# A change to a kernel

A Trainium2 kernel in raw Bass. Each change is traced through the code before it is run; then its result is given, and at the end why.

## The inputs

From the reference program:

~~~python
kernel_name = 'mk_xattn_ffn_d1_seqx_r2_58cb96'
~~~

The reference program's inputs, by name, type and shape:

~~~text
x: float32 [2, 2048, 512]
ctx_768: float32 [2, 77, 384]
L0_xattn_Wq: float32 [512, 512]
L0_xattn_bq: float32 [512]
L0_xattn_Wk: float32 [384, 512]
L0_xattn_bk: float32 [512]
L0_xattn_Wv: float32 [384, 512]
L0_xattn_bv: float32 [512]
L0_xattn_Wo: float32 [512, 512]
L0_xattn_bo: float32 [512]
L0_ffn_U1: float32 [512, 128]
L0_ffn_V1: float32 [128, 2048]
L0_ffn_b1: float32 [2048]
L0_ffn_U2: float32 [2048, 128]
L0_ffn_V2: float32 [128, 512]
L0_ffn_b2: float32 [512]
~~~

## The kernel

This version passes the check below. Parts that the changes do not touch are left out, as marked.

~~~python
import concourse.bass as bass
from concourse import mybir
from contextlib import ExitStack
F32 = mybir.dt.float32
F32R = mybir.dt.float32r
ALU = mybir.AluOpType
ACT = mybir.ActivationFunctionType
AX = mybir.AxisListType
P = 128
B, S, D = 2, 2048, 512
KV, CKV = 77, 384
H = 16
DH = D // H
GH = P // DH
G = H // GH
GW = GH * KV
HKV = H * KV
NCH = -(-HKV // P)
KD = D // P
KC = CKV // P
R, FF = 128, 2048
NFF = FF // P
EPS = 1e-5
CLAMP = 10000.0
SCALE = DH ** -0.5
PAIRS = [(c, g) for g in range(G) for c in range(NCH) if c * P < (g + 1) * GW and (c + 1) * P > g * GW]
NP = len(PAIRS)
TA = 256
NA = B * S // TA
TPB = S // P
TB = 512
UB = TB // P
NB = B * S // TB
def num(j, b, d=0):
    return 2 * j + (b + d)
def there(total, j, b, d):
    return not isinstance(j, int) or 0 <= 2 * j + b + d < total
def shift(j, b, d):
    return j + (b + d) // 2, (b + d) % 2
def is_block(n, j, b):
    return isinstance(j, int) and 2 * j + b == n
def until(eng, sem, value):
    if not isinstance(value, int) or value > 0:
        eng.wait_ge(sem, value)
def pairs(eng, total, body):
    head = 2 if total > 8 else 1
    for j in range(head):
        body(j)
    with eng.Fori(head, total // 2 - 1) as j:
        body(j)
    body(total // 2 - 1)
    body(total // 2)
def xattn_ffn(nc, x, ctx, wq, bq, wk, bk, wv, bv, wo, bo, u1, v1, b1, u2, v2, b2, out):
    x_t = x.rearrange("b (t p) d -> (b t) p d", p=P)
    y_dram = nc.dram_tensor("y_between", [B * S, D], F32).ap()
# ... lines 56 to 59 left out
    with stack:
        def sb(name, shape, dt=F32):
            return stack.enter_context(nc.sbuf_tensor(name, shape, dt))
        def sem(name):
            return stack.enter_context(nc.semaphore(name))
        wqo_r = sb("wqo_r", [P, 2 * 2 * KD * D], F32R)
        wq_r = wqo_r[:, 0:2 * KD * D].rearrange("p (h k n) -> p h k n", h=2, k=KD)
        wo_r = wqo_r[:, 2 * KD * D:].rearrange("p (h k n) -> p h k n", h=2, k=KD)
# ... lines 68 to 70 left out
        vblk = vb_t[:, :].rearrange("p (b h c n) -> p b h c n", b=B, h=2, c=NP)
# ... lines 72 to 89 left out
        ss = sb("ss", [P, 4 * NCH * P])
        sc = ss[:, :].rearrange("p (s w) -> p s w", s=4)
# ... lines 92 to 95 left out
        wv_f = ss[:, KD * D:KD * D + KC * D].rearrange("p (k n) -> p k n", k=KC)
        ctx_f = ss[0:KV, (KD + KC) * D:(KD + KC) * D + B * CKV].rearrange("p (b c) -> p b c", b=B)
        wo_f = xb
        vpl_f = fw[:, 0:B * NP * P].rearrange("p (b c n) -> p b c n", b=B, c=NP)
        wk_f = fw[:, B * NP * P:B * NP * P + KC * D].rearrange("p (k n) -> p k n", k=KC)
        once = sb("once", [P, KC * B * KV + G * B * KV + B * D])
        ctxt_f = once[:, 0:KC * B * KV].rearrange("p (k b w) -> p k b w", k=KC, b=B)
        kt_f = once[:, KC * B * KV:(KC + G) * B * KV].rearrange("p (g b w) -> p g b w", g=G, b=B)
        v_f = once[0:KV, (KC + G) * B * KV:].rearrange("p (b d) -> p b d", b=B)
# ... lines 105 to 111 left out
        bias_row = sb("bias_row", [P, D])
# ... lines 113 to 115 left out
        ident = sb("ident", [P, P])
# ... lines 117 to 128 left out
        bank = [stack.enter_context(nc.psum_tensor(f"bank{i}", [P, 512], F32)) for i in range(4, 8)]
        ps_s = stack.enter_context(nc.psum_tensor("ps_s", [P, 4, 512], F32))
        B4, B5, B6, B7 = bank
# ... lines 132 to 138 left out
        in_bias, in_bv, in_bo, in_b2, bias_turned = (sem(n) for n in ("in_bias", "in_bv", "in_bo", "in_b2", "bias_turned"))
        in_ffn, v_placed = sem("in_ffn"), sem("v_placed")
        const_ready, zeroed = sem("const_ready"), sem("zeroed")
        ctx_turned, ctx_copied, k_full, v_full, k_copied, v_copied = (
            sem(n) for n in ("ctx_turned", "ctx_copied", "k_full", "v_full", "k_copied", "v_copied"))
        wq_hi, wq_lo, wq_lo_pool, wo_hi, wo_lo, kb_hi, kb_lo, vb_hi, vb_lo, pad_zero, bias_ready = (
            sem(n) for n in ("wq_hi", "wq_lo", "wq_lo_pool", "wo_hi", "wo_lo", "kb_hi", "kb_lo", "vb_hi", "vb_lo",
                             "pad_zero", "bias_ready"))
# ... lines 147 to 152 left out
        pt_full, pt_hi, pt_lo, pv_full, ot_hi, ot_lo, o_full, xb_done, y_done = (
            sem(n) for n in ("pt_full", "pt_hi", "pt_lo", "pv_full", "ot_hi", "ot_lo", "o_full",
                             "xb_done", "y_done"))
# ... lines 156 to 166 left out
        PASSES = ((0, 0), (0, 1), (1, 0))
        def tile_row(j, b, u):
            return 2 * j + (b * TPB + u)
        def v_pieces(h):
            r, end = h * KV, (h + 1) * KV
            while r < end:
                c = r // P
                n = min(end, (c + 1) * P) - r
                yield PAIRS.index((c, h // GH)), r % P, r - h * KV, n
                r += n
        N_PIECES = sum(len(list(v_pieces(h))) for h in range(H))
        block = stack.enter_context(nc.Block())
        def k_heads(b, part):
            for i in range(GH):
                p0 = i * DH
                yield (kblk[p0:p0 + DH, b, part, :, i * KV:(i + 1) * KV], kt_f[p0:p0 + DH, :, b, :])
        wq_half = lambda w, half: w[:, :, half * D // 2:(half + 1) * D // 2]
        TURNS, DOWNS = (4, 6, 8, 10), (5, 7, 9, 11)
        @block.sync
        def _(sp):
            def held(value):
                return value if isinstance(value, int) else sp.snap(value)
            def load_x(j, b):
                jj, bb = j, b
                for u in range(2):
                    k = 2 * bb + u
                    row = held(tile_row(jj, bb, u))
                    until(sp, z_done, 2 * (2 * jj + bb - 2) + u + 1)
                    sp.dma_start(xa[:, k, :], x_t[row, :, :]).then_inc(in_x[k], 16)
# ... lines 196 to 201 left out
            load_x(0, 1)
            sp.dma_start(wv_f, wv.rearrange("(k p) n -> p k n", p=P)).then_inc(in_wv, 16)
            sp.dma_start(wo_f, wo.rearrange("(k p) n -> p k n", p=P)).then_inc(in_wo, 16)
            load_x(1, 0)
            load_x(1, 1)
            sp.wait_ge(v_copied, 2)
            sp.wait_ge(zeroed, 2)
            for h in range(H):
                for c, p0, kv0, n in v_pieces(h):
                    d0 = (h % GH) * DH
                    sp.dma_start(vpl_f[p0:p0 + n, :, c, d0:d0 + DH],
                                 v_f[kv0:kv0 + n, :, h * DH:(h + 1) * DH]).then_inc(v_placed, 16)
            def load_ffn():
                sp.wait_ge(vb_lo, B)
                sp.wait_ge(k_full, 1)
                sp.dma_start(v1_f, v1).then_inc(in_ffn, 16)
                sp.dma_start(u2_f, u2.rearrange("(k p) n -> p k n", p=P)).then_inc(in_ffn, 16)
                sp.dma_start(u1_f, u1.rearrange("(k p) n -> p k n", p=P)).then_inc(in_ffn, 16)
                sp.dma_start(v2_f, v2).then_inc(in_ffn, 16)
            def load_y(j, b):
                at, used = held(j + b * (S // TB)), held(UB * (2 * j + b - 1))
                until(sp, z2_done, used)
                until(sp, yb_done, used)
                sp.dma_start(ya[b], y_b[at, :, :, :]).then_inc(in_y[b], 16)
            def body(j):
                for b in range(2):
                    if is_block(0, j, b):
                        sp.wait_ge(wo_lo, 1)
                    if is_block(3, j, b):
                        load_ffn()
                    if there(NA, j, b, 3) and not is_block(0, j, b):
                        load_x(*shift(j, b, 3))
                    if there(NA, j, b, -2):
                        for u in range(2):
                            k = 2 * b + u
                            row = held(tile_row(j - 1, b, u))
                            sp.wait_ge(y_done, 2 * num(j, b, -2) + u + 1)
                            sp.dma_start(y_t[row, :, :], xb[:, k, :]).then_inc(y_out[k], 16)
                    if is_block(NA - 2, j, b):
                        for k in range(2):
                            sp.wait_ge(y_out[k], 16 * (TB // TA))
                        sp.wait_ge(z_done, 2 * NA)
                        load_y(0, 0)
                    if is_block(NA, j, b):
                        for k in range(2, 4):
                            sp.wait_ge(y_out[k], 16 * (TB // TA))
                        sp.wait_ge(ffn_lo[1], 1)
                        load_y(0, 1)
                    if there(NA, j, b, 0):
                        for u in range(2):
                            k = 2 * b + u
                            row = held(tile_row(j, b, u))
                            until(sp, y_out[k], 16 * j)
                            sp.dma_start(xb[:, k, :], x_t[row, :, :]).then_inc(in_xb[k], 16)
# ... lines 256 to 258 left out
            def body2(j):
                for b in range(2):
                    if there(NB, j, b, 2):
                        load_y(j + 1, b)
                    if there(NB, j, b, -1):
                        jj, bb = shift(j, b, -1)
                        for t in range(UB):
                            row = held(UB * jj + (bb * TPB + t))
                            sp.wait_ge(o2_done, UB * num(j, b, -1) + t + 1)
                            sp.dma_start(out_t[row, :, :], yb[bb][:, t, :])\
                              .then_inc(outs[bb], 16)
            pairs(sp, NB, body2)
            for b in range(2):
                sp.wait_ge(outs[b], 16 * UB * (NB // 2))
        @block.gpsimd
        def _(pool):
            pool.memset(ident[:, :], 0.0).then_inc(const_ready, 1)
            pool.memset(mhalf[:, :], -0.5).then_inc(const_ready, 1)
            pool.memset(eps_c[:, :], EPS).then_inc(const_ready, 1)
# ... lines 278 to 280 left out
            def rstd_of(j, b):
                n = 2 * j + b
                pool.wait_ge(mv_done, 2 * n + 2)
                until(pool, z_done, 2 * n - 2)
                pool.tensor_tensor(var_e[:, 2 * b:2 * b + 2], mv[:, 2 * b:2 * b + 2, 1], eps_c[:, 0:2],
                                   ALU.add).then_inc(var_done, 1)
                pool.wait_ge(var_done, n + 1)
                pool.tensor_tensor(rstd[:, 2 * b:2 * b + 2], var_e[:, 2 * b:2 * b + 2], mhalf[:, 0:2],
                                   ALU.pow).then_inc(rstd_done, 1)
            pool.memset(kb_t[:, :].bitcast(F32), 0.0).then_inc(zeroed, 1)
            rstd_of(0, 0)
            pool.memset(vpl_f, 0.0).then_inc(zeroed, 1)
            pool.wait_ge(wq_hi, 2)
            pool.tensor_tensor(wq_half(wq_r[:, 1, :, :], 1), wq_half(wq_f, 1),
                               wq_half(wq_r[:, 0, :, :], 1).bitcast(F32), ALU.subtract).then_inc(wq_lo_pool, 1)
            rstd_of(0, 1)
            rstd_of(1, 0)
            def heads(t, k):
                return t[:, k, 0:HKV].rearrange("p (h w) -> p h w", h=H)
            def subtract_max(j, b, u):
                k = 2 * b + u
                pool.wait_ge(s_max, 2 * num(j, b) + u + 1)
                pool.tensor_tensor(heads(sc, k), heads(sc, k),
                                   smax[:, k, :].unsqueeze(2).broadcast_to([P, H, KV]),
                                   ALU.subtract).then_inc(s_sub, 1)
            def normalise(j, b, u):
                k = 2 * b + u
                pool.wait_ge(s_rec, 2 * num(j, b) + u + 1)
                pool.tensor_tensor(heads(sc, k), heads(sc, k),
                                   rsum[:, k, :].unsqueeze(2).broadcast_to([P, H, KV]),
                                   ALU.mult).then_inc(s_norm, 1)
            def x_plus_bo(j, b, u):
                k = 2 * b + u
                pool.wait_ge(in_xb[k], 16 * (j + 1))
                pool.tensor_tensor(xb[:, k, :], xb[:, k, :], bias_row[:, :], ALU.add).then_inc(xb_done, 1)
            def rstd2_of(j, b):
                n = 2 * j + b
                pool.wait_ge(mv2, UB * (n + 1))
                until(pool, z2_done, UB * n)
                pool.tensor_tensor(var_b[:, :, 0], mv_b[:, :, 1], eps_c[:, :], ALU.add).then_inc(var2, 1)
                pool.wait_ge(var2, n + 1)
                pool.tensor_tensor(rstd_b[:, :, 0], var_b[:, :, 0], mhalf[:, :], ALU.pow).then_inc(rstd2, 1)
            pool.wait_ge(in_bo, 16)
            def body(j):
                for b in range(2):
                    if there(NA, j, b, -1):
                        normalise(*shift(j, b, -1), 1)
                    if there(NA, j, b, 0):
                        subtract_max(j, b, 0)
                    if there(NA, j, b, -1):
                        x_plus_bo(*shift(j, b, -1), 0)
                        x_plus_bo(*shift(j, b, -1), 1)
                    if is_block(NA - 1, j, b):
                        rstd2_of(0, 0)
                    if there(NA, j, b, 0):
                        subtract_max(j, b, 1)
                        normalise(j, b, 0)
                    if there(NA, j, b, 3):
                        rstd_of(*shift(j, b, 3))
                    if isinstance(j, int) and j == 0:
                        pool.wait_ge(vb_hi, b + 1)
                        pool.tensor_tensor(vblk[:, b, 1, :, :], vpl_f[:, b, :, :],
                                           vblk[:, b, 0, :, :].bitcast(F32), ALU.subtract).then_inc(vb_lo, 1)
            pairs(pool, NA, body)
            def y_plus_b2(j, b, t):
                if t == 0:
                    pool.wait_ge(in_y[b], 16 * (j + 1))
                    until(pool, outs[b], 16 * UB * j)
                pool.tensor_tensor(yb[b][:, t, :], ya[b][:, t, :], bias_row[:, :], ALU.add).then_inc(yb_done, 1)
            pool.wait_ge(in_b2, 16)
            pool.wait_ge(ffn_lo[3], 1)
# ... lines 352 to 356 left out
            def body2(j):
                for b in range(2):
                    for c in range(NFF):
                        if c % 2 and there(NB, j, b, 0):
                            pool.wait_ge(h_hi_act, 8 * num(j, b) + c // 2 + 1)
                            pool.tensor_tensor(hs[:, c % 4, 1, :], hg[:, c % 4, :],
                                               hs[:, c % 4, 0, :].bitcast(F32), ALU.subtract)\
                                .then_inc(h_lo_pool, 1)
                        if c == 11 and there(NB, j, b, 2):
                            rstd2_of(j + 1, b)
                        if c in (12, 13, 14, 15) and there(NB, j, b, 1):
                            y_plus_b2(*shift(j, b, 1), c - 12)
            pairs(pool, NB, body2)
        @block.scalar
        def _(act):
            for row, v in ((0, bq), (G, bk), (2 * G, b1)):
                n = v.shape[0] // P
                act.dma_start(bias_f[row:row + n, :], v.rearrange("(g p) -> g p", p=P)).then_inc(in_bias, 16)
            act.dma_start(bias_row[:, :], bv.partition_broadcast(P)).then_inc(in_bv, 16)
            def turned_z(j, b):
                n = 2 * j + b
                for u, bk_ in ((0, B6), (1, B4)):
                    act.wait_ge(zt_full, 2 * n + u + 1)
                    act.activation(zt[:, 0, :, u * P:(u + 1) * P],
                                   bk_[:, :].rearrange("p (k t) -> p k t", k=KD), ACT.Copy).then_inc(zt_hi, 1)
            def q_high(j, b, half):
                n = 2 * j + b
                act.wait_ge(q_full, 2 * n + half + 1)
                for i in range(2):
                    g = 2 * half + i
                    hi = act.activation(qt[:, b, 0, g, :], B4[:, i * TA:(i + 1) * TA], ACT.Identity,
                                        bias=bq_c[:, g:g + 1])
                hi.then_inc(q_hi, 1)
            def k_high(b):
                for dst, src in k_heads(b, 0):
                    last = act.activation(dst, src, ACT.Copy)
                last.then_inc(kb_hi, 1)
# ... lines 394 to 400 left out
            act.wait_ge(bias_ready, 1)
            q_high(0, 0, 0)
            k_high(1)
            q_high(0, 0, 1)
            act.wait_ge(in_wo, 16)
            act.activation(wo_r[:, 0, :, :], wo_f, ACT.Copy).then_inc(wo_hi, 1)
            act.wait_ge(v_copied, 2)
            act.dma_start(bias_row[:, :], bo.partition_broadcast(P)).then_inc(in_bo, 16)
            turned_z(0, 1)
            def probs_high(j, b, u, parts):
                s = 2 * (2 * j + b) + u
                for part in parts:
                    c0, bk_ = 4 * part, (B5, B6, B5)[part]
                    nch = min(4, NCH - c0)
                    act.wait_ge(pt_full, 3 * s + (part + 1))
                    act.activation(pt[:, 0, c0:c0 + nch, u * P:(u + 1) * P],
                                   bk_[:, 0:nch * P].rearrange("p (c t) -> p c t", c=nch),
                                   ACT.Copy).then_inc(pt_hi, 1)
            def exponent(j, b, u):
                k = 2 * b + u
                act.wait_ge(s_sub, 2 * num(j, b) + u + 1)
                act.activation(sc[:, k, 0:HKV], sc[:, k, 0:HKV], ACT.Exp).then_inc(s_exp, 1)
            def heads_high(j, b):
                n = 2 * j + b
                for half, bk_ in ((0, B5), (1, B6)):
                    act.wait_ge(pv_full, 2 * n + half + 1)
                    act.activation(ot[:, 0, 2 * half:2 * half + 2, :],
                                   bk_[:, :].rearrange("p (g t) -> p g t", g=2), ACT.Copy).then_inc(ot_hi, 1)
            def ffn_high(i):
                hi, src = ((u1_r[:, 0, :, :], u1_f), (v1_r[:, 0, :], v1_f), (v2_r[:, 0, :], v2_f),
                           (u2_r[:, 0, :, :], u2_f))[i]
                act.activation(hi, src, ACT.Copy).then_inc(ffn_hi[i], 1)
            def turned_z2(j, b, t):
                act.wait_ge(z2t_full, UB * (2 * j + b) + t + 1)
                act.activation(z2t[:, 0, :, t * P:(t + 1) * P],
                               z2_bank(j, b, t).rearrange("p (k t) -> p k t", k=KD),
                               ACT.Copy).then_inc(z2t_hi, 1)
            def p1_high(j, b):
                act.wait_ge(p1_full, 2 * j + b + 1)
                act.activation(p1t[:, b, 0, :], p1_bank(j, b)[:, :], ACT.Copy).then_inc(p1_hi, 1)
            def body(j):
                for b in range(2):
                    before, after = there(NA, j, b, -1), there(NA, j, b, 1)
                    for u in range(2):
                        if before:
                            probs_high(*shift(j, b, -1), u, (0, 1))
                        if after:
                            q_high(*shift(j, b, 1), u)
                        if before:
                            probs_high(*shift(j, b, -1), u, (2,))
                        if u == 0 and there(NA, j, b, 0):
                            exponent(j, b, 0)
                    if there(NA, j, b, 2):
                        turned_z(j + 1, b)
                    if is_block(NA - 2, j, b):
                        act.wait_ge(q_full, 2 * NA)
                        act.wait_ge(in_ffn, 4 * 16)
                        ffn_high(0)
                        ffn_high(2)
                    if is_block(NA - 1, j, b):
                        act.wait_ge(s_full, 2 * NA)
                        ffn_high(1)
                        for t in range(UB):
                            turned_z2(0, 0, t)
                    if there(NA, j, b, 0):
                        exponent(j, b, 1)
                    if is_block(0, j, b):
                        act.wait_ge(v_placed, 16 * N_PIECES)
                        for bb in range(B):
                            act.activation(vblk[:, bb, 0, :, :], vpl_f[:, bb, :, :], ACT.Copy).then_inc(vb_hi, 1)
                    if before:
                        heads_high(*shift(j, b, -1))
                    if is_block(NA - 1, j, b):
                        p1_high(0, 0)
                    if is_block(NA, j, b):
                        ffn_high(3)
            pairs(act, NA, body)
            act.wait_ge(xb_done, 2 * NA)
            act.dma_start(bias_row[:, :], b2.partition_broadcast(P)).then_inc(in_b2, 16)
            def q2_high(j, b):
                act.wait_ge(u2_done, NFF * (2 * j + b + 1))
                act.activation(q2t[:, 0, :], (B4, B5)[b][:, :], ACT.Copy).then_inc(q2_hi, 1)
            def body2(j):
                for b in range(2):
                    for c in range(NFF):
                        if there(NB, j, b, 0):
                            n = NFF * num(j, b) + c
                            act.wait_ge(h_full, n + 1)
                            if not isinstance(j, int) or n >= 4:
                                if c % 2:
                                    act.wait_ge(h_lo_pool, 8 * num(j, b) + (c + 1) // 2 - 2)
                                else:
                                    act.wait_ge(h_lo, 8 * num(j, b) + c // 2 - 1)
                            act.activation(hg[:, c % 4, :], ps_s[:, c % 4, :], ACT.Gelu_apprx_tanh,
                                           bias=b1_c[:, c:c + 1]).then_inc(h_gelu, 1)
# ... lines 496 to 509 left out
        def _(dve):
            def norm_stats(j, b, u):
                k = 2 * b + u
                n = 2 * (2 * j + b) + u
                dve.wait_ge(in_x[k], 16 * (j + 1))
                until(dve, z_done, n - 3)
                dve.bn_stats(stats[:, k, :], xa[:, k, :]).then_inc(stats_done, 1)
                dve.wait_ge(stats_done, n + 1)
                dve.memset(stall[:, :], 0.0)
                dve.bn_aggr(mv[:, k, :], stats[:, k, :]).then_inc(mv_done, 1)
            def norm_z(j, b):
                n = 2 * j + b
                dve.wait_ge(rstd_done, n + 1)
                for u in range(2):
                    k = 2 * b + u
                    until(dve, zt_full, 2 * n + u - 1)
                    dve.tensor_scalar(z[:, u, :], xa[:, k, :], mv[:, k, 0:1], rstd[:, k:k + 1],
                                      ALU.subtract, ALU.mult).then_inc(z_done, 1)
            def turned_z(j, b):
                n = 2 * j + b
                for u, bk_ in ((0, B6), (1, B4)):
                    dve.wait_ge(zt_hi, 2 * n + u + 1)
                    dve.tensor_tensor(zt[:, 1, :, u * P:(u + 1) * P],
                                      bk_[:, :].rearrange("p (k t) -> p k t", k=KD),
                                      zt[:, 0, :, u * P:(u + 1) * P].bitcast(F32),
                                      ALU.subtract).then_inc(zt_lo, 1)
            def q_low(j, b, half):
                n = 2 * j + b
                dve.wait_ge(q_hi, 2 * n + half + 1)
                for i in range(2):
                    g = 2 * half + i
                    lo = dve.scalar_tensor_tensor(qt[:, b, 1, g, :], B4[:, i * TA:(i + 1) * TA],
                                                  bq_c[:, g:g + 1], qt[:, b, 0, g, :].bitcast(F32),
                                                  ALU.add, ALU.subtract)
                lo.then_inc(q_lo, 1)
            def k_low(b):
                dve.wait_ge(kb_hi, b + 1)
                for (dst, src), (hi, _) in zip(k_heads(b, 1), k_heads(b, 0)):
                    last = dve.tensor_tensor(dst, src, hi.bitcast(F32), ALU.subtract)
                last.then_inc(kb_lo, 1)
            def v_sum(b):
                dve.wait_ge(v_full, b + 1)
                dve.tensor_tensor(v_f[:, b, :], ps_s[0:KV, 2 + b, :], bias_row[0:KV, :],
                                  ALU.add).then_inc(v_copied, 1)
            dve.wait_ge(ctx_turned, 1)
            dve.tensor_copy(once[:, 0:KC * B * KV], B7[:, 0:KC * B * KV]).then_inc(ctx_copied, 1)
            dve.wait_ge(bias_turned, 1)
            dve.tensor_copy(bias_c[:, :], B5[:, 0:2 * G + NFF]).then_inc(bias_ready, 1)
            norm_stats(0, 0, 0)
            norm_stats(0, 0, 1)
            norm_z(0, 0)
            dve.wait_ge(k_full, 1)
            dve.wait_ge(bias_ready, 1)
            for g in range(G):
                src = ps_s[:, g // 3, (g % 3) * B * KV:(g % 3 + 1) * B * KV]
                last = dve.tensor_scalar(kt_f[:, g, :, :].rearrange("p b w -> p (b w)"), src,
                                         bk_c[:, g:g + 1], SCALE, ALU.add, ALU.mult)
            last.then_inc(k_copied, 1)
            dve.wait_ge(wq_hi, 1)
            dve.tensor_tensor(wq_half(wq_r[:, 1, :, :], 0), wq_half(wq_f, 0),
                              wq_half(wq_r[:, 0, :, :], 0).bitcast(F32), ALU.subtract).then_inc(wq_lo, 1)
            turned_z(0, 0)
            norm_stats(0, 1, 0)
            norm_stats(0, 1, 1)
            k_low(0)
            q_low(0, 0, 0)
            norm_z(0, 1)
            dve.wait_ge(in_bv, 16)
            v_sum(0)
            k_low(1)
            q_low(0, 0, 1)
            v_sum(1)
            for k in range(4):
                last = dve.memset(sc[:, k, HKV:], 0.0)
            last.then_inc(pad_zero, 1)
            turned_z(0, 1)
            norm_stats(1, 0, 0)
            norm_stats(1, 0, 1)
            def clip(j, b, u):
                k, s = 2 * b + u, 2 * (2 * j + b) + u
                dve.wait_ge(s_full, s + 1)
                until(dve, pt_full, 3 * (s - 3))
                dve.tensor_scalar(sc[:, k, 0:HKV].rearrange("p (g w) -> p g w", g=G), ps_s[:, :, 0:GW],
                                  CLAMP, -CLAMP, ALU.min, ALU.max).then_inc(s_clip, 1)
            def heads(k):
                return sc[:, k, 0:HKV].rearrange("p (h w) -> p h w", h=H)
            def maxima(j, b, u):
                k, s = 2 * b + u, 2 * (2 * j + b) + u
                dve.wait_ge(s_clip, s + 1)
                dve.tensor_reduce(smax[:, k, :], heads(k), AX.X, ALU.max).then_inc(s_max, 1)
            def sums(j, b, u):
                k, s = 2 * b + u, 2 * (2 * j + b) + u
                dve.wait_ge(s_exp, s + 1)
                dve.tensor_reduce(ssum[:, k, :], heads(k), AX.X, ALU.add).then_inc(s_sum, 1)
                dve.wait_ge(s_sum, s + 1)
                dve.reciprocal(rsum[:, k, :], ssum[:, k, :]).then_inc(s_rec, 1)
            def probs_low(j, b, u, parts):
                s = 2 * (2 * j + b) + u
                for part in parts:
                    c0, bk_ = 4 * part, (B5, B6, B5)[part]
                    nch = min(4, NCH - c0)
                    dve.wait_ge(pt_hi, 3 * s + (part + 1))
                    dve.tensor_tensor(pt[:, 1, c0:c0 + nch, u * P:(u + 1) * P],
                                      bk_[:, 0:nch * P].rearrange("p (c t) -> p c t", c=nch),
                                      pt[:, 0, c0:c0 + nch, u * P:(u + 1) * P].bitcast(F32),
                                      ALU.subtract).then_inc(pt_lo, 1)
            def heads_low(j, b):
                n = 2 * j + b
                for half, bk_ in ((0, B5), (1, B6)):
                    dve.wait_ge(ot_hi, 2 * n + half + 1)
                    dve.tensor_tensor(ot[:, 1, 2 * half:2 * half + 2, :],
                                      bk_[:, :].rearrange("p (g t) -> p g t", g=2),
                                      ot[:, 0, 2 * half:2 * half + 2, :].bitcast(F32),
                                      ALU.subtract).then_inc(ot_lo, 1)
            def y_sum(j, b, u):
                k, s = 2 * b + u, 2 * (2 * j + b) + u
                dve.wait_ge(o_full, s + 1)
                dve.wait_ge(xb_done, s + 1)
                dve.tensor_tensor(xb[:, k, :], B7[:, :], xb[:, k, :], ALU.add).then_inc(y_done, 1)
            def ffn_low(i):
                lo, src, hi = ((u1_r[:, 1, :, :], u1_f, u1_r[:, 0, :, :]), (v1_r[:, 1, :], v1_f, v1_r[:, 0, :]),
                               (v2_r[:, 1, :], v2_f, v2_r[:, 0, :]), (u2_r[:, 1, :, :], u2_f, u2_r[:, 0, :, :]))[i]
                dve.wait_ge(ffn_hi[i], 1)
                dve.tensor_tensor(lo, src, hi.bitcast(F32), ALU.subtract).then_inc(ffn_lo[i], 1)
            def norm_stats2(j, b, t):
                n = UB * (2 * j + b) + t
                dve.wait_ge(in_y[b], 16 * (j + 1))
                dve.bn_stats(stats_b[:, t, :], ya[b][:, t, :]).then_inc(stats2, 1)
                dve.wait_ge(stats2, n + 1)
                dve.memset(stall[:, :], 0.0)
                dve.bn_aggr(mv_b[:, t, :], stats_b[:, t, :]).then_inc(mv2, 1)
            def norm_z2(j, b, t):
                n = 2 * j + b
                dve.wait_ge(rstd2, n + 1)
                until(dve, z2t_full, UB * (n - 1) + t + 1)
                dve.tensor_scalar(z2[:, t, :], ya[b][:, t, :], mv_b[:, t, 0:1], rstd_b[:, t, :],
                                  ALU.subtract, ALU.mult).then_inc(z2_done, 1)
            def turned_z2(j, b, t):
                dve.wait_ge(z2t_hi, UB * (2 * j + b) + t + 1)
                dve.tensor_tensor(z2t[:, 1, :, t * P:(t + 1) * P],
                                  z2_bank(j, b, t).rearrange("p (k t) -> p k t", k=KD),
                                  z2t[:, 0, :, t * P:(t + 1) * P].bitcast(F32),
                                  ALU.subtract).then_inc(z2t_lo, 1)
            def p1_low(j, b):
                dve.wait_ge(p1_hi, 2 * j + b + 1)
                dve.tensor_tensor(p1t[:, b, 1, :], p1_bank(j, b)[:, :], p1t[:, b, 0, :].bitcast(F32),
                                  ALU.subtract).then_inc(p1_lo, 1)
            def body(j):
                for b in range(2):
                    here, before, after = there(NA, j, b, 0), there(NA, j, b, -1), there(NA, j, b, 1)
                    for u in range(2):
                        if here:
                            clip(j, b, u)
                        if before:
                            probs_low(*shift(j, b, -1), u, (0,))
                        if here:
                            maxima(j, b, u)
                        if before:
                            probs_low(*shift(j, b, -1), u, (1,))
                        if u == 1 and here:
                            sums(j, b, 0)
                        if after:
                            q_low(*shift(j, b, 1), u)
                        if before:
                            probs_low(*shift(j, b, -1), u, (2,))
                        if u == 0 and is_block(0, j, b):
                            dve.wait_ge(wo_hi, 1)
                            dve.tensor_tensor(wo_r[:, 1, :, :], wo_f, wo_r[:, 0, :, :].bitcast(F32),
                                              ALU.subtract).then_inc(wo_lo, 1)
                        if u == 0 and there(NA, j, b, 2):
                            norm_z(j + 1, b)
                        if there(NA, j, b, -2):
                            y_sum(j - 1, b, u)
                        if there(NA, j, b, 3):
                            norm_stats(*shift(j, b, 3), u)
                        if u == 0 and is_block(NA - 1, j, b):
                            for t in range(UB):
                                norm_z2(0, 0, t)
                    if there(NA, j, b, 2):
                        turned_z(j + 1, b)
                    if is_block(NA - 2, j, b):
                        for t in range(UB):
                            norm_stats2(0, 0, t)
                        ffn_low(0)
                        ffn_low(2)
                    if is_block(NA - 1, j, b):
                        for t in range(UB):
                            turned_z2(0, 0, t)
                    if here:
                        sums(j, b, 1)
                    if is_block(NA - 1, j, b):
                        ffn_low(1)
                    if before:
                        heads_low(*shift(j, b, -1))
                    if is_block(NA - 1, j, b):
                        p1_low(0, 0)
                    if is_block(NA, j, b):
                        ffn_low(3)
            pairs(dve, NA, body)
            def q2_low(j, b):
                dve.wait_ge(q2_hi, 2 * j + b + 1)
                dve.tensor_tensor(q2t[:, 1, :], (B4, B5)[b][:, :], q2t[:, 0, :].bitcast(F32),
                                  ALU.subtract).then_inc(q2_lo, 1)
            def out_sum(j, b, t):
                n = UB * (2 * j + b) + t
                dve.wait_ge(o2_full, n + 1)
                dve.wait_ge(yb_done, n + 1)
                dve.tensor_tensor(yb[b][:, t, :], B7[:, :], yb[b][:, t, :],
                                  ALU.add).then_inc(o2_done, 1)
# ... lines 719 to 722 left out
            def body2(j):
                for b in range(2):
                    for c in range(NFF):
                        if there(NB, j, b, 0):
                            n = NFF * num(j, b) + c
                            if c % 2 == 0:
# ... lines 729 to 731 left out
                                dve.tensor_copy(hs[:, c % 4, 0, :], hg[:, c % 4, :]).then_inc(h_hi, 1)
                                dve.wait_ge(h_hi, 8 * num(j, b) + c // 2 + 1)
                                dve.tensor_tensor(hs[:, c % 4, 1, :], hg[:, c % 4, :],
                                                  hs[:, c % 4, 0, :].bitcast(F32), ALU.subtract)\
# ... lines 736 to 750 left out
        def _(pe):
            def product(ps, lhs, rhs, first=True, last=True):
                for i, (a, c) in enumerate(PASSES):
                    mm = pe.matmul(ps, lhs(a), rhs(c), start=first and i == 0,
                                   stop=last and i == len(PASSES) - 1)
                return mm
            def turn_z(j, b):
                n = 2 * j + b
                for u, bk_ in ((0, B6), (1, B4)):
                    pe.wait_ge(z_done, 2 * n + u + 1)
                    if u == 0:
                        if isinstance(j, int) and n < 3:
                            until(pe, zt_lo, 2 * n - 1)
                        else:
                            pe.wait_ge(pt_lo, 6 * n - 13)
                    else:
                        until(pe, q_lo, 2 * n)
                    for k in range(KD):
                        last = pe.transpose(bk_[:, k * P:(k + 1) * P], z[:, u, k * P:(k + 1) * P],
                                            ident[:, :])
                    last.then_inc(zt_full, 1)
            def project_q(j, b, half):
                n = 2 * j + b
                pe.wait_ge(zt_lo, 2 * n + 2)
                if half:
                    pe.wait_ge(q_lo, 2 * n + 1)
                for i in range(2):
                    g = 2 * half + i
                    for k in range(KD):
                        last = product(B4[:, i * TA:(i + 1) * TA],
                                       lambda a: wq_r[:, a, k, g * P:(g + 1) * P],
                                       lambda a: zt[:, a, k, :], k == 0, k == KD - 1)
                last.then_inc(q_full, 1)
            def scores(j, b, u):
                n = 2 * j + b
                pe.wait_ge(q_lo, 2 * n + 2)
                until(pe, s_clip, 2 * n + u)
                for g in range(G):
                    last = product(ps_s[:, g, 0:GW], lambda a: qt[:, b, a, g, u * P:(u + 1) * P],
                                   lambda a: kblk[:, b, a, g, :])
                last.then_inc(s_full, 1)
            def turn_probs(j, b, u, parts):
                k, n = 2 * b + u, 2 * j + b
                s = 2 * n + u
                for part in parts:
                    bk_ = (B5, B6, B5)[part]
                    if part == 0:
                        pe.wait_ge(s_norm, s + 1)
                        if u == 0:
                            until(pe, ot_lo, 2 * n - 1)
                        else:
                            pe.wait_ge(pt_lo, 3 * s)
                    elif part == 1 and u == 0:
                        if isinstance(j, int) and n == 0:
                            pe.wait_ge(zt_lo, 5)
                        else:
                            pe.wait_ge(ot_lo, 2 * n)
                    elif part == 2:
                        pe.wait_ge(pt_lo, 3 * s + 1)
                    for c in range(4 * part, min(4 * part + 4, NCH)):
# ... lines 811 to 826 left out
            def project_out(j, b, u):
                n = 2 * j + b
                pe.wait_ge(ot_lo, 2 * n + 2)
                until(pe, y_done, 2 * n + u)
                for k in range(KD):
                    last = product(B7[:, :], lambda a: ot[:, a, k, u * P:(u + 1) * P],
                                   lambda a: wo_r[:, a, k, :], k == 0, k == KD - 1)
                last.then_inc(o_full, 1)
# ... lines 835 to 847 left out
            def project_u1(j, b):
                n = 2 * j + b
                pe.wait_ge(z2t_lo, UB * (n + 1))
                for k in range(KD):
                    last = product(p1_bank(j, b)[:, :], lambda a: u1_r[:, a, k, :], lambda a: z2t[:, a, k, :],
                                   k == 0, k == KD - 1)
                last.then_inc(p1_full, 1)
            def v_product(b):
                for k in range(KC):
                    last = pe.matmul(ps_s[0:KV, 2 + b, :], ctxt_f[:, k, b, :], wv_f[:, k, :],
                                     start=k == 0, stop=k == KC - 1)
                last.then_inc(v_full, 1)
            pe.wait_ge(const_ready, 4)
            pe.wait_ge(in_ctx, 16)
            for k in range(KC):
                for b in range(B):
                    o = (k * B + b) * KV
                    last = pe.transpose(B7[:, o:o + KV], ctx_f[:, b, k * P:(k + 1) * P], ident[0:KV, 0:KV])
            last.then_inc(ctx_turned, 1)
            pe.wait_ge(in_bias, 3 * 16)
            pe.transpose(B5[:, 0:2 * G + NFF], bias_f[:, :], ident[0:2 * G + NFF, 0:2 * G + NFF])\
              .then_inc(bias_turned, 1)
            pe.wait_ge(ctx_copied, 1)
            pe.wait_ge(in_wk, 16)
            for g in range(G):
                for k in range(KC):
                    last = pe.matmul(ps_s[:, g // 3, (g % 3) * B * KV:(g % 3 + 1) * B * KV],
                                     wk_f[:, k, g * P:(g + 1) * P],
                                     ctxt_f[:, k, :, :].rearrange("p b w -> p (b w)"),
                                     start=k == 0, stop=k == KC - 1)
            last.then_inc(k_full, 1)
            turn_z(0, 0)
            pe.wait_ge(wq_lo, 1)
            project_q(0, 0, 0)
            pe.wait_ge(in_wv, 16)
            v_product(0)
            pe.wait_ge(wq_lo_pool, 1)
            project_q(0, 0, 1)
            v_product(1)
            turn_z(0, 1)
            pe.wait_ge(kb_lo, 1)
            pe.wait_ge(v_copied, 2)
            def body(j):
                for b in range(2):
                    here, before, after = there(NA, j, b, 0), there(NA, j, b, -1), there(NA, j, b, 1)
                    for u in range(2):
                        if is_block(1, j, b) and u == 0:
                            pe.wait_ge(kb_lo, 2)
                        if here:
                            scores(j, b, u)
                        if before:
                            if isinstance(j, int) and num(j, b, -1) == 0 and u == 0:
                                pe.wait_ge(pad_zero, 1)
                            turn_probs(*shift(j, b, -1), u, (0, 1))
                        if after:
                            project_q(*shift(j, b, 1), u)
                        if before:
                            turn_probs(*shift(j, b, -1), u, (2,))
                        if there(NA, j, b, -2):
                            if isinstance(j, int) and num(j, b, -2) == 0 and u == 0:
                                pe.wait_ge(wo_lo, 1)
                            project_out(j - 1, b, u)
                    if there(NA, j, b, 2):
                        turn_z(j + 1, b)
                    if is_block(NA - 1, j, b):
                        pe.wait_ge(s_clip, 2 * NA)
                        for t in range(UB):
                            turn_z2(0, 0, t)
                    if before:
                        if isinstance(j, int) and num(j, b, -1) < B:
                            pe.wait_ge(vb_lo, num(j, b, -1) + 1)
                        weigh_values(*shift(j, b, -1))
                    if is_block(NA - 1, j, b):
                        pe.wait_ge(ffn_lo[0], 1)
                        project_u1(0, 0)
            pairs(pe, NA, body)
            def hidden(j, b, c):
                n = 2 * j + b
                if c == 0:
                    pe.wait_ge(p1_lo, n + 1)
                if not isinstance(j, int) or NFF * n + c >= 4:
                    pe.wait_ge(h_gelu, NFF * n + c - 3)
                product(ps_s[:, c % 4, :], lambda a: v1_r[:, a, c * P:(c + 1) * P],
                        lambda a: p1t[:, b, a, :]).then_inc(h_full, 1)
            def project_u2(j, b, c):
                n = 2 * j + b
                if c % 2:
                    pe.wait_ge(h_lo_pool, 8 * n + (c + 1) // 2)
                else:
                    pe.wait_ge(h_lo, 8 * n + c // 2 + 1)
                if c == 0:
                    until(pe, q2_lo, n - 1)
                product((B4, B5)[b][:, :], lambda a: u2_r[:, a, c, :], lambda a: hs[:, c % 4, a, :],
                        c == 0, c == NFF - 1).then_inc(u2_done, 1)
            def project_v2(j, b, t):
                n = 2 * j + b
                pe.wait_ge(q2_lo, n + 1)
                until(pe, o2_done, UB * n + t)
                product(B7[:, :], lambda a: q2t[:, a, t * P:(t + 1) * P],
                        lambda a: v2_r[:, a, :]).then_inc(o2_full, 1)
# ... lines 948 to 966 left out
_NAMES = ["x", "ctx_768", "L0_xattn_Wq", "L0_xattn_bq", "L0_xattn_Wk", "L0_xattn_bk", "L0_xattn_Wv",
          "L0_xattn_bv", "L0_xattn_Wo", "L0_xattn_bo", "L0_ffn_U1", "L0_ffn_V1", "L0_ffn_b1",
          "L0_ffn_U2", "L0_ffn_V2", "L0_ffn_b2"]
def kernel(**inputs):
# ... lines 971 to 975 left out
    for name in _NAMES:
        a = np.ascontiguousarray(inputs[name])
        arrays[f"in_{name}"] = a
        args.append(nc.dram_tensor(f"in_{name}", a.shape, mybir.dt.from_np(a.dtype), kind="ExternalInput").ap())
    out = nc.dram_tensor("out", inputs["x"].shape, F32, kind="ExternalOutput").ap()
# ... lines 981 to 984 left out
~~~

## The check

Each version is built for the chip and then run in the instruction-level simulator with its race detector on. The run must end, and the outputs must be finite and agree with the reference within bounds. A version can fail by a data race, a semaphore race, a deadlock, NaN or inf, wrong values, a read of memory that it has not written, or a refusal by the build. The simulator fills memory that was never written with NaN and refuses most reads of bytes that still belong to an earlier tile. The race detector takes semaphore waits and drains, with what follows from them, as order. Queue order serves between TensorE's matmuls and transposes, except in the row-tile case below; on another engine it does not order a compute instruction's write after an earlier compute instruction's read, whatever the distance. It also counts as data races, when nothing orders them, two engines on one PSUM bank and 32-partition quadrant, reads included; two matmuls from different row tiles of one tiling mode into one bank and quadrant; and two Pool instructions in which different Q7 cores both read or both write the same 16 partitions, the cores being counted from each operand's start partition. A wait on an engine's compute instruction covers its earlier compute instructions. Most reads of SBUF or PSUM bytes last written under another tensor's name are refused, padding included.

## Change 1, to the kernel above

~~~diff
--- before.py
+++ after.py
@@ -295,6 +295,9 @@
                                wq_half(wq_r[:, 0, :, :], 1).bitcast(F32), ALU.subtract).then_inc(wq_lo_pool, 1)
             rstd_of(0, 1)
             rstd_of(1, 0)
+            pool.wait_ge(wo_hi, 1)
+            pool.tensor_tensor(wo_r[:, 1, :, :], wo_f, wo_r[:, 0, :, :].bitcast(F32),
+                               ALU.subtract).then_inc(wo_lo, 1)
             def heads(t, k):
                 return t[:, k, 0:HKV].rearrange("p (h w) -> p h w", h=H)
             def subtract_max(j, b, u):
@@ -311,6 +314,8 @@
                                    ALU.mult).then_inc(s_norm, 1)
             def x_plus_bo(j, b, u):
                 k = 2 * b + u
+                if is_block(0, j, b) and u == 0:
+                    pool.wait_ge(in_bo, 16)
                 pool.wait_ge(in_xb[k], 16 * (j + 1))
                 pool.tensor_tensor(xb[:, k, :], xb[:, k, :], bias_row[:, :], ALU.add).then_inc(xb_done, 1)
             def rstd2_of(j, b):
@@ -320,13 +325,17 @@
                 pool.tensor_tensor(var_b[:, :, 0], mv_b[:, :, 1], eps_c[:, :], ALU.add).then_inc(var2, 1)
                 pool.wait_ge(var2, n + 1)
                 pool.tensor_tensor(rstd_b[:, :, 0], var_b[:, :, 0], mhalf[:, :], ALU.pow).then_inc(rstd2, 1)
-            pool.wait_ge(in_bo, 16)
             def body(j):
                 for b in range(2):
                     if there(NA, j, b, -1):
                         normalise(*shift(j, b, -1), 1)
                     if there(NA, j, b, 0):
                         subtract_max(j, b, 0)
+                    if is_block(1, j, b) or is_block(2, j, b):
+                        bb = num(j, b, -1)
+                        pool.wait_ge(vb_hi, bb + 1)
+                        pool.tensor_tensor(vblk[:, bb, 1, :, :], vpl_f[:, bb, :, :],
+                                           vblk[:, bb, 0, :, :].bitcast(F32), ALU.subtract).then_inc(vb_lo, 1)
                     if there(NA, j, b, -1):
                         x_plus_bo(*shift(j, b, -1), 0)
                         x_plus_bo(*shift(j, b, -1), 1)
@@ -337,10 +346,6 @@
                         normalise(j, b, 0)
                     if there(NA, j, b, 3):
                         rstd_of(*shift(j, b, 3))
-                    if isinstance(j, int) and j == 0:
-                        pool.wait_ge(vb_hi, b + 1)
-                        pool.tensor_tensor(vblk[:, b, 1, :, :], vpl_f[:, b, :, :],
-                                           vblk[:, b, 0, :, :].bitcast(F32), ALU.subtract).then_inc(vb_lo, 1)
             pairs(pool, NA, body)
             def y_plus_b2(j, b, t):
                 if t == 0:
@@ -404,8 +409,6 @@
             q_high(0, 0, 1)
             act.wait_ge(in_wo, 16)
             act.activation(wo_r[:, 0, :, :], wo_f, ACT.Copy).then_inc(wo_hi, 1)
-            act.wait_ge(v_copied, 2)
-            act.dma_start(bias_row[:, :], bo.partition_broadcast(P)).then_inc(in_bo, 16)
             turned_z(0, 1)
             def probs_high(j, b, u, parts):
                 s = 2 * (2 * j + b) + u
@@ -448,6 +451,9 @@
                             q_high(*shift(j, b, 1), u)
                         if before:
                             probs_high(*shift(j, b, -1), u, (2,))
+                        if u == 0 and is_block(0, j, b):
+                            act.wait_ge(v_copied, 2)
+                            act.dma_start(bias_row[:, :], bo.partition_broadcast(P)).then_inc(in_bo, 16)
                         if u == 0 and there(NA, j, b, 0):
                             exponent(j, b, 0)
                     if there(NA, j, b, 2):
@@ -549,7 +555,7 @@
                 last.then_inc(kb_lo, 1)
             def v_sum(b):
                 dve.wait_ge(v_full, b + 1)
-                dve.tensor_tensor(v_f[:, b, :], ps_s[0:KV, 2 + b, :], bias_row[0:KV, :],
+                dve.tensor_tensor(v_f[:, b, :], (B5, B7)[b][0:KV, :], bias_row[0:KV, :],
                                   ALU.add).then_inc(v_copied, 1)
             dve.wait_ge(ctx_turned, 1)
             dve.tensor_copy(once[:, 0:KC * B * KV], B7[:, 0:KC * B * KV]).then_inc(ctx_copied, 1)
@@ -571,6 +577,8 @@
             turned_z(0, 0)
             norm_stats(0, 1, 0)
             norm_stats(0, 1, 1)
+            norm_stats(1, 0, 0)
+            norm_stats(1, 0, 1)
             k_low(0)
             q_low(0, 0, 0)
             norm_z(0, 1)
@@ -578,13 +586,7 @@
             v_sum(0)
             k_low(1)
             q_low(0, 0, 1)
-            v_sum(1)
-            for k in range(4):
-                last = dve.memset(sc[:, k, HKV:], 0.0)
-            last.then_inc(pad_zero, 1)
             turned_z(0, 1)
-            norm_stats(1, 0, 0)
-            norm_stats(1, 0, 1)
             def clip(j, b, u):
                 k, s = 2 * b + u, 2 * (2 * j + b) + u
                 dve.wait_ge(s_full, s + 1)
@@ -666,16 +668,17 @@
                             maxima(j, b, u)
                         if before:
                             probs_low(*shift(j, b, -1), u, (1,))
+                        if u == 0 and is_block(0, j, b):
+                            v_sum(1)
+                            for k in range(4):
+                                last = dve.memset(sc[:, k, HKV:], 0.0)
+                            last.then_inc(pad_zero, 1)
                         if u == 1 and here:
                             sums(j, b, 0)
                         if after:
                             q_low(*shift(j, b, 1), u)
                         if before:
                             probs_low(*shift(j, b, -1), u, (2,))
-                        if u == 0 and is_block(0, j, b):
-                            dve.wait_ge(wo_hi, 1)
-                            dve.tensor_tensor(wo_r[:, 1, :, :], wo_f, wo_r[:, 0, :, :].bitcast(F32),
-                                              ALU.subtract).then_inc(wo_lo, 1)
                         if u == 0 and there(NA, j, b, 2):
                             norm_z(j + 1, b)
                         if there(NA, j, b, -2):
@@ -796,8 +799,10 @@
                     bk_ = (B5, B6, B5)[part]
                     if part == 0:
                         pe.wait_ge(s_norm, s + 1)
-                        if u == 0:
-                            until(pe, ot_lo, 2 * n - 1)
+                        if u == 0 and isinstance(j, int) and n == 0:
+                            pe.wait_ge(v_copied, 1)
+                        elif u == 0:
+                            pe.wait_ge(ot_lo, 2 * n - 1)
                         else:
                             pe.wait_ge(pt_lo, 3 * s)
                     elif part == 1 and u == 0:
@@ -854,10 +859,14 @@
                 last.then_inc(p1_full, 1)
             def v_product(b):
                 for k in range(KC):
-                    last = pe.matmul(ps_s[0:KV, 2 + b, :], ctxt_f[:, k, b, :], wv_f[:, k, :],
+                    last = pe.matmul((B5, B7)[b][0:KV, :], ctxt_f[:, k, b, :], wv_f[:, k, :],
                                      start=k == 0, stop=k == KC - 1)
                 last.then_inc(v_full, 1)
+            def keep_warm(n):
+                for i in range(n):
+                    pe.transpose(B6[:, 0:P], ident[:, :], ident[:, :])
             pe.wait_ge(const_ready, 4)
+            keep_warm(12)
             pe.wait_ge(in_ctx, 16)
             for k in range(KC):
                 for b in range(B):
@@ -867,6 +876,7 @@
             pe.wait_ge(in_bias, 3 * 16)
             pe.transpose(B5[:, 0:2 * G + NFF], bias_f[:, :], ident[0:2 * G + NFF, 0:2 * G + NFF])\
               .then_inc(bias_turned, 1)
+            keep_warm(16)
             pe.wait_ge(ctx_copied, 1)
             pe.wait_ge(in_wk, 16)
             for g in range(G):
@@ -883,10 +893,8 @@
             v_product(0)
             pe.wait_ge(wq_lo_pool, 1)
             project_q(0, 0, 1)
-            v_product(1)
             turn_z(0, 1)
             pe.wait_ge(kb_lo, 1)
-            pe.wait_ge(v_copied, 2)
             def body(j):
                 for b in range(2):
                     here, before, after = there(NA, j, b, 0), there(NA, j, b, -1), there(NA, j, b, 1)
@@ -895,6 +903,8 @@
                             pe.wait_ge(kb_lo, 2)
                         if here:
                             scores(j, b, u)
+                        if is_block(0, j, b) and u == 0:
+                            v_product(1)
                         if before:
                             if isinstance(j, int) and num(j, b, -1) == 0 and u == 0:
                                 pe.wait_ge(pad_zero, 1)
@@ -906,6 +916,7 @@
                         if there(NA, j, b, -2):
                             if isinstance(j, int) and num(j, b, -2) == 0 and u == 0:
                                 pe.wait_ge(wo_lo, 1)
+                                pe.wait_ge(v_copied, 2)
                             project_out(j - 1, b, u)
                     if there(NA, j, b, 2):
                         turn_z(j + 1, b)
~~~

### Trace

1. The hunks in order.
- Pool: the `wo_lo` subtract moves from DVE to Pool, after `rstd_of(1, 0)`; it reads `wo_f` (= `xb`) and `wo_r` hi, and writes `wo_r` lo.
- Pool: the `in_bo` wait moves into `x_plus_bo`, guarded by `is_block(0, j, b) and u == 0`.
- Pool: the `vb_lo` subtract moves from blocks 0 and 1 to blocks 1 and 2, after `subtract_max(j, b, 0)`.
- Act: the bo DMA into `bias_row` moves into block 0, after `q_high(0,1,0)`.
- DVE: `v_sum` reads B5 (b=0) and B7 (b=1) instead of `ps_s`; `norm_stats(1,0,*)` comes earlier; `v_sum(1)` and the pad memset move into block 0.
- PE: a `v_copied >= 1` wait at turn_probs part 0 of block 0; `v_product` goes to B5/B7; `keep_warm` writes B6; `v_product(1)` moves after `scores(0,0,0)`; the `v_copied >= 2` wait moves before `project_out`.

2. How are j and b numbered in `pairs`? With NA = 16, head = 2: j = 0 and 1 are ints, the loop covers j = 2 to 6, and 7 and 8 are ints. `is_block(2, j, b)` holds at j=1, b=0, an int. `num(1,0,-1)` = 1 and `num(0,1,-1)` = 0, so bb = 0, 1. The numbering closes.

3. Pool `wo_lo`. `wo_hi` comes from act after `in_wo`; act reaches it after `q_high(0,0,1)`, which needs `q_full >= 2`. PE's `project_q(0,0,1)` needs `wq_lo_pool`, issued earlier on Pool, and `q_lo >= 1`. Pool before `wo_lo` runs `rstd_of(0,1)` (`mv_done >= 4`, z_done: 2n-2 = 0) and `rstd_of(1,0)`, n=2: `mv_done >= 6`, `z_done >= 2`. DVE now runs both stats before `k_low(0)`. `z_done` 2 comes from `norm_z(0,0)`. No cycle there. `norm_stats(1,0,u)` has n = 4, 5 and `until(z_done, 1)` and `2`, from `norm_z(0,0)`. Its `stats`/`mv` slots are k = 0, 1, and `mv` 0, 1 was read by Pool's `rstd_of(0,0)` (`rstd_done` 1, waited for in `norm_z(0,0)`) and by `norm_z(0,0)` itself (z_done). Before overwriting `mv[:, 1]`, n=5 waits for z_done 2; k=0 waits for z_done 1, which covers the first z. `in_x[0] >= 32` needs `load_x(1,0)`, j=1, b=0: `until(z_done, 2*(2-2)+u+1)` = 1, 2. SP has not blocked before that on DVE progress, since `load_x(1,1)` (needing z_done 3, 4) follows it. But does anything on SP's omitted lines differ? They are unchanged. This closes.

4. The reordered count semaphores: `stats_done` values follow n = 0..5 in program order, and `mv_done` likewise, so the numbering stays 1 to 6. Closed by `dve.wait_ge(stats_done, n + 1)`.

5. Act ahead of `wo_hi`: `k_high(1)`, `q_high(0,0,1)`; `in_wo` from SP, issued before `load_x(1,0)`. `wo_f` is `xb`; SP's first `xb` load in block 0 waits `wo_lo >= 1`, now Pool's, which follows its reads of `xb`. Act's read of `xb` precedes through `wo_hi`. Does Pool's read pair within one instruction matter? It is one instruction. The previous Pool instruction touches `rstd`; the cores share ranges 0-127 identically, so no different core meets the same 16 partitions. Operands are SBUF, fp32 and bitcast fp32; output F32R, as `wq_lo_pool` already does on Pool. PE's `wo_lo >= 1` at `project_out` covers it.

6. SP in block 0 waits `wo_lo`, then at `there(NA, j, b, 3)` loads. Pool in pre-body needs nothing from SP past `load_x(1,0)`. SP before its body waits `v_copied >= 2`, now delivered in DVE block 0. Question: does DVE reach `v_sum(1)` without SP? DVE's path: `turned_z(0,1)` needs act `zt_hi` 4, PE `turn_z(0,1)`; then block 0 `clip(0,0,0)` needs `scores`, `maxima`, then `v_sum(1)` needs `v_full >= 2`. PE issues `v_product(1)` right after `scores(0,0,0)`. SP's `load_x(1,1)` needs z_done 4 from `norm_z(0,1)`, `rstd_done >= 2`, `rstd_of(0,1)`. All earlier. Then SP places v; `zeroed >= 2` is already given. Closes.

7. PE pre-body: `kb_lo >= 1` from `k_low(0)`; `scores(0,0,0)` needs `q_lo >= 2` and writes `ps_s[:, g, 0:GW]`, GW = 308, all four banks. Removed: the `v_copied >= 2` wait that ordered `ps_s` banks 2, 3 after v_sum. These banks now hold no v. The k product used `ps_s` banks 0 and 1; DVE read them up to `k_copied`, and `q_lo` 2 is later on DVE than that, so the wait orders it. Closes.

8. `v_product(0)` in B5. Last B5 reader: DVE `tensor_copy(bias_c, B5)` → `bias_ready`. PE order: transpose to B5, ..., `turn_z(0,0)` waits `z_done >= 1, 2`, and DVE's `norm_z(0,0)` follows the bias copy, so z_done covers it. B5 write by PE then follows. It runs between `project_q(0,0,0)` and `project_q(0,0,1)`; DVE `v_sum(0)` waits `v_full >= 1`. Next PE write of B5: `turn_probs(0,0,0)` part 0 with `v_copied >= 1`. The matmul covers 77 partitions, `start` at k=0 and a group of KC=3 in a bank of its own. Column width D = 512 fits the bank exactly.

9. `v_product(1)` in B7. Previous B7 users: the ctx transpose and DVE's copy, `ctx_copied`, which PE waits for before the k product. Next B7 writer: `project_out(0,0,0)`, in block 2, with `v_copied >= 2`. Does any printed line use B7 between? turn_probs uses B5/B6, weigh_values' output is read from B5/B6 by `heads_high`. `z2_bank`'s definition is left out; it is used at block NA-1, long afterwards. Operands `ctxt_f` (in `once`) and `wv_f` (in `ss`): `wv_f` lies in `ss[:, 2048:2048+1536]`, and `sc` is `ss` viewed as [4, NCH*128]. HKV = 1232, NCH = 10, so each slot is 1280 columns: sc[0] = 0..1279, sc[1] = 1280..2559, sc[2] = 2560..3839. `wv_f` = 2048..3583 therefore overlaps sc[1] and sc[2].

10. Can an `sc` write land on `wv_f` before `v_product(1)` has read it? DVE `clip(0,0,0)` writes sc[0], columns 0..1231: no overlap with `wv_f`. That range is the area before 2048, of which the printed owner is not shown as such, but `wq_f` is read by `wq_lo_pool` and by DVE's `wq_lo`, and PE's `project_q(0,0,1)` waited `wq_lo_pool`; `q_lo` 2 and `s_full` carry that to DVE. Next writes: the pads, `sc[:, k, 1232:]`, k=1 at 2512..2559 and k=2 at 3792..; the first lies in `wv_f`, but comes after `v_sum(1)`, whose `v_full >= 2` covers the matmul. `clip(0,0,1)` writes sc[1] afterwards. Pool `subtract_max(0,0,0)` and act's `exponent` touch sc[0]. Closed by moving the pads behind `v_sum(1)`.

11. `ctx_f` is `ss[0:77, 3584:4352]`, in sc[2] and sc[3]; it is read by the ctx transposes, before `ctx_turned`. Closed. Is `once` recycled? `v_f` is read by SP's placements; `load_ffn` waits `vb_lo >= B` and `k_full`, at block 3. `vb_lo` 2 now comes at Pool block 2; SP at block 3 waits for it. Does Pool in block 2 need SP block 3? Pool block 2 wants `subtract_max(1,0,0)`: `s_max` 5, from `scores(1,0,0)`, then `vb_hi` 2 from act block 0. `x_plus_bo` for block 1 needs `in_xb` loaded in SP block 1. No cycle; `load_x` of block 4 and later is needed later by DVE `norm_stats(block+3)`: DVE block 2 wants the block 5 x, loaded in SP block 2. SP block 2 waits `y_done >= 1` for block 0.

12. Does SP block 2 → y_done → `project_out(0,0,*)` in PE block 2 → `ot_lo` 2 → `weigh_values(0,0)` in PE block 1 → `vb_lo >= 1` from Pool block 1 hold? Pool block 1 runs `normalise(0,0,1)`, `subtract_max(0,1,0)`, then the vb subtract, which needs `vb_hi >= 1`: act block 0's `v_placed`, after `exponent(0,0,1)`. That exponent needs `s_sub` 2 from Pool block 0. Then `x_plus_bo(0,0,0)` waits `in_bo`: act DMA in block 0 after `v_copied >= 2`. The act wait sits before `exponent(0,0,0)`; DVE gives v_sum(1) before `sums(0,0,0)`, after `maxima`; it needs only PE. Before it act runs `q_high(0,1,0)`, needing `project_q(0,1,0)` on PE, after `v_product(1)`: `zt_lo >= 4`, from DVE pre-body. Closes.

13. PE's `weigh_values` for n=1 is in block 2 and waits `vb_lo >= 2`, from Pool block 2 after `subtract_max(1,0,0)`; this needs `scores(1,0,0)` at the start of PE block 2. Fine. `y_sum` in DVE block 2 for block 0 needs `xb_done`, given in Pool block 1. In Pool block 2 the subtraction precedes `normalise(1,0,0)`. No cycle.

14. `bias_row` overwrite: v_sum(0), v_sum(1) read bv; the DMA waits `v_copied >= 2`. First bo read has `in_bo >= 16`. `xb_done` later orders b2. Closes.

15. `keep_warm(12)`: transposes `ident` into B6 after `const_ready >= 4`; the four increments include omitted lines, yet the original waits there for ident too. B6 next: keep_warm(16) and `turn_z(0,0)` u=0, all PE in queue order, with no other engine reading B6 until `zt_full`. Output fp32, 128 columns, matching `ident` F32. Full 128 rows, one row tile. After `ctx_turned`, keep_warm touches only B6, while DVE reads B7 and B5. Closes.

16. B4 neighbours: with `v_product(1)` removed, `turn_z(0,1)` u=0 writes B6 with n=1 `zt_lo >= 1`; u=1 writes B4 with `q_lo >= 2`. Those waits are unchanged.

17. turn_probs part 0, u=0: `until(ot_lo, 2n-1)` becomes a plain `wait_ge` for n ≥ 1: value 1 at n=1, the same as before; in the loop j is a register, so the non-int branch waits likewise. For n=0 the v wait replaces no wait. Part 1, u=0 for n=0 waits `zt_lo >= 5`, B6 of block 2's turn_z in PE block 0; DVE `turned_z(1,0)` gives 5. Unchanged.

18. DVE `norm_z(1,0)` in block 0 needs `rstd_done` 3, before Pool's `wo_lo`. The pad read, `turn_probs` in PE block 1, keeps `pad_zero >= 1`. Pool's heads ops stop at HKV. Does `vpl_f`, in `fw`, get overwritten before Pool's later read? `ffn` loads wait `vb_lo >= B`. Act's reads precede through `vb_hi`.

19. Forecast: nothing found fails. The riskiest access is `v_product(1)` reading `wv_f` while `clip(0,0,0)` writes `ss`; columns 0..1231 miss 2048..3583, and `dve.wait_ge(v_full, b + 1)` guards the rest. The left-out lines on `fw` and the banks leave a small doubt. A pass is expected.

Verdict before the run: it passes the check (chance of passing: 82 in 100).

### Result

The version passed the check.

## Why change 1 passed

A near version failed with a data race:

~~~text
RaceCondition: Single-core race (core 0)
READ(ss) without proper synchronization with prior op WRITE(ss) which is DVE instruction #46, but this READ is only synchronized with DVE instructions through #44.
Prior Instruction I-2029 : DVE Memset out=[dt.float32@ss_set+2512:[[5120, 128], [1, 48]]] mode=Const constant=0 
Current Instruction I-3559 :  PE Matmult out=[dt.float32@bank7_set:[[512, 77], [1, 512]]] in=[dt.float32@ss_set+2048:[[5120, 128], [1, 512]], dt.float32@once_set+77:[[2102, 128], [1, 77]]] start_tensor_calc=True stop_tensor_calc=False tile_size=(128, 128) tile_position=(0, 0) 
~~~

From that version to this one:

~~~diff
--- before.py
+++ after.py
@@ -315,4 +315,6 @@
             def x_plus_bo(j, b, u):
                 k = 2 * b + u
+                if is_block(0, j, b) and u == 0:
+                    pool.wait_ge(in_bo, 16)
                 pool.wait_ge(in_xb[k], 16 * (j + 1))
                 pool.tensor_tensor(xb[:, k, :], xb[:, k, :], bias_row[:, :], ALU.add).then_inc(xb_done, 1)
@@ -324,5 +326,4 @@
                 pool.wait_ge(var2, n + 1)
                 pool.tensor_tensor(rstd_b[:, :, 0], var_b[:, :, 0], mhalf[:, :], ALU.pow).then_inc(rstd2, 1)
-            pool.wait_ge(in_bo, 16)
             def body(j):
                 for b in range(2):
@@ -409,6 +410,4 @@
             act.wait_ge(in_wo, 16)
             act.activation(wo_r[:, 0, :, :], wo_f, ACT.Copy).then_inc(wo_hi, 1)
-            act.wait_ge(v_copied, 2)
-            act.dma_start(bias_row[:, :], bo.partition_broadcast(P)).then_inc(in_bo, 16)
             turned_z(0, 1)
             def probs_high(j, b, u, parts):
@@ -453,4 +452,7 @@
                         if before:
                             probs_high(*shift(j, b, -1), u, (2,))
+                        if u == 0 and is_block(0, j, b):
+                            act.wait_ge(v_copied, 2)
+                            act.dma_start(bias_row[:, :], bo.partition_broadcast(P)).then_inc(in_bo, 16)
                         if u == 0 and there(NA, j, b, 0):
                             exponent(j, b, 0)
@@ -585,7 +587,4 @@
             k_low(1)
             q_low(0, 0, 1)
-            for k in range(4):
-                last = dve.memset(sc[:, k, HKV:], 0.0)
-            last.then_inc(pad_zero, 1)
             turned_z(0, 1)
             def clip(j, b, u):
@@ -672,4 +671,7 @@
                         if u == 0 and is_block(0, j, b):
                             v_sum(1)
+                            for k in range(4):
+                                last = dve.memset(sc[:, k, HKV:], 0.0)
+                            last.then_inc(pad_zero, 1)
                         if u == 1 and here:
                             sums(j, b, 0)
~~~

The weak point is `v_product(1)`, now issued after `scores(0,0,0)`. It still reads `wv_f`, columns 2048 to 3583 of `ss`, which also lie under `sc`. Each slot of `sc` is 1280 columns, so the pad of slot 1 is columns 2512 to 2559, inside the first 512-column slab of `wv_f`.

The passing code keeps the pads behind the product: in block 0 DVE runs `v_sum(1)`, whose `dve.wait_ge(v_full, b + 1)` waits for 2, and only then `dve.memset(sc[:, k, HKV:], 0.0)`. `clip(0, 0, 0)`, earlier on DVE, writes columns 0 to 1231 and misses `wv_f`; `clip(0, 0, 1)` comes after that wait.

In the near version the memsets stood before `turned_z(0, 1)`, ahead of `v_sum(1)`. The message names exactly this pair: I-2029 writes `ss_set+2512`, 48 columns, and I-3559 reads `ss_set+2048`, 512 columns. The matmul was synchronized with DVE only through #44, and the memset is #46.

The deciding rule, from the check, is that different engines' accesses to the same bytes, one of them a write, need a wait between them. The code adds that only product-before-memset is right: a wait the other way would feed zeros in place of weights (not run).

On a chip. No chip run of this version is shown, and a pass in the simulator leaves that open.

The trace in hindsight. Step 10, with the layout from step 9, decided it: "Closed by moving the pads behind `v_sum(1)`". Its columns recount correctly, and the near version's message confirms the overlap at 2512.

Step 6 has one false phrase: "SP in block 0 waits `wo_lo`, then at `there(NA, j, b, 3)` loads". The line adds `and not is_block(0, j, b)`, so block 0 calls no `load_x`; block 3's x was requested by `load_x(1, 1)` before the body. The conclusion stands.

The remarks on `wq_f` (step 10), on `z2_bank` and `weigh_values` (step 9), and on `fw` (steps 18 and 19) rested partly on left-out lines. The pass settles those doubts for the simulator only.

To carry over. When a product is moved later in a kernel whose buffers share one tensor, compute the columns of its operands in that tensor and check that each later owner's writes, padding memsets included, wait for the product.
